# A change to a kernel

A Trainium2 kernel in Tile for eight cores. Each change is traced through the code before it is run; then its result is given, and at the end why.

## The inputs

From the reference program:

~~~python
kernel_name = 'mk_sandwich_d2_jaxref_r8_ad774d'
~~~

The reference program's inputs, by name, type and shape, before any split over the cores:

~~~text
L0_attn_hidden_states: bfloat16 [8, 256, 256]
L0_attn_w_qkv: bfloat16 [256, 768]
L0_attn_b_qkv: bfloat16 [768]
L0_attn_w_proj: bfloat16 [256, 256]
L0_attn_b_proj: bfloat16 [256]
L0_ffn_router_w: bfloat16 [256, 64]
L0_ffn_router_bias: bfloat16 [64]
L0_ffn_wg: bfloat16 [64, 256, 64]
L0_ffn_wu: bfloat16 [64, 256, 64]
L0_ffn_wd: bfloat16 [64, 64, 256]
L0_ffn_swg: bfloat16 [2, 256, 256]
L0_ffn_swu: bfloat16 [2, 256, 256]
L0_ffn_swd: bfloat16 [2, 256, 256]
L1_attn_W_in: bfloat16 [9248, 256]
L1_attn_conv_w: bfloat16 [512, 1, 4]
L1_attn_conv_b: bfloat16 [512]
L1_attn_A_log: bfloat16 [32]
L1_attn_D_param: bfloat16 [512]
L1_attn_dt_bias: bfloat16 [32]
L1_attn_W_out: bfloat16 [256, 512]
L1_ffn_W0: bfloat16 [1024, 256]
L1_ffn_bias0: bfloat16 [1024]
L1_ffn_W1: bfloat16 [256, 1024]
L1_ffn_bias1: bfloat16 [256]
~~~

## The kernel

This version passes the check below. Lines that stand in the diff are not repeated here, as marked.

~~~python
import math
import numpy as np
import ml_dtypes
from concourse import mybir
import concourse.bass as bass
BF = mybir.dt.bfloat16
F32 = mybir.dt.float32
ACTF = mybir.ActivationFunctionType
ALU = mybir.AluOpType
AX = mybir.AxisListType
def input_shard_spec():
    return {"L0_attn_hidden_states": (("core_a", "core_b", "hbm"), None, None)}
def _consts():
    bf = ml_dtypes.bfloat16
    ident = np.eye(128, dtype=np.float32)
    q = np.arange(128)
    mask = np.where(q[None, :] <= q[:, None], 0.0, -1.0e30).astype(np.float32)
    rows = np.zeros((2, 1280), np.float32)
    rows[0, 0:256] = 1.0
    rows[1, 0:256] = np.arange(256)
    slopes = np.float32([2.0 ** (-0.5 * (i + 1)) for i in range(16)])
    for h in range(16):
        r = slopes[h]
        for s in range(3):
            v = np.float32(np.asarray(r, bf))
            rows[0, 256 + 32 * h + 17 + s] = v
            r = np.float32(r - v)
            rows[1, 768 + 32 * h + 17 + s] = 1.0
        rows[0, 768 + 32 * h + 16] = 1.0
    eh = np.zeros((128, 32), np.float32)
    for s in range(3):
        for h in range(32):
            eh[32 * s + h, h] = 1.0
    big = np.concatenate([ident, mask, eh], axis=1).astype(bf)
    rows = rows.astype(bf)
    tri = (q[:, None] <= q[None, :]).astype(np.float32)
    tri2 = (q[:, None] > q[None, :]).astype(np.float32)
    return big, rows, np.concatenate([tri, tri2], axis=1).astype(np.float32)
def kernel(tc, ins, outs):
    nc = tc.nc
    out = outs[0]
    PE, V, A, G = nc.tensor, nc.vector, nc.scalar, nc.gpsimd
    cb_np, row_np, tri_np = _consts()
    row_d = nc.inline_tensor(row_np, name="kconst_row")
    cb_d = nc.inline_tensor(cb_np, name="kconst_bf")
    tri_d = nc.inline_tensor(tri_np, name="kconst_f32")
    def bcast(ap1d, n):
        return bass.AP(tensor=ap1d.tensor, offset=ap1d.offset, ap=[[0, 128], [1, n]])
    from contextlib import ExitStack
    with ExitStack() as es:
        wp = es.enter_context(tc.tile_pool(name="wp", bufs=1))
        sp = es.enter_context(tc.tile_pool(name="sp", bufs=2))
        sm = es.enter_context(tc.tile_pool(name="sm", bufs=2))
        rot = es.enter_context(tc.tile_pool(name="rot", bufs=4))
        pw = es.enter_context(tc.tile_pool(name="pw", bufs=4, space=bass.MemoryType.PSUM))
        pp = es.enter_context(tc.tile_pool(name="pp", bufs=1, space=bass.MemoryType.PSUM))
        pa = es.enter_context(tc.tile_pool(name="pa", bufs=2, space=bass.MemoryType.PSUM))
        def wk(dt=F32):
            return pw.tile([128, 512 if dt == F32 else 1024], dt, name="wk", tag="wk")
        def pk(t, dt=F32):
            return pp.tile([128, 512 if dt == F32 else 1024], dt, name=f"pk{t}", tag=f"pk{t}")
        def acc():
            return pa.tile([128, 512], F32, name="acc", tag="acc")
        x_in = ins["L0_attn_hidden_states"]
        cst = wp.tile([128, 288], BF, name="cst")
        rowc = wp.tile([128, 1280], BF, name="rowc")
        bA = wp.tile([128, 1024], BF, name="bA")
        wqkv = wp.tile([128, 2, 768], BF, name="wqkv")
        va = wp.tile([128, 2, 16, 17], BF, name="va")
        mhalf = wp.tile([128, 1], F32, name="mhalf")
        bB = wp.tile([128, 1824], BF, name="bB")
        zer = wp.tile([128, 272], BF, name="zer")
# ... lines 73 to 97 stand in the diff
        wproj = wp.tile([128, 2, 256], BF, name="wproj")
        nc.sync.dma_start(out=wproj[:], in_=ins["L0_attn_w_proj"].rearrange("(k p) n -> p k n", k=2))
        rw = wp.tile([128, 2, 64], BF, name="rw")
        nc.sync.dma_start(out=rw[:], in_=ins["L0_ffn_router_w"].rearrange("(p k) n -> p k n", k=2))
        rbias = wp.tile([128, 64], BF, name="rbias")
        nc.sync.dma_start(out=rbias[:], in_=bcast(ins["L0_ffn_router_bias"][:], 64))
        alog = wp.tile([128, 32], BF, name="alog")
        nc.sync.dma_start(out=alog[:], in_=bcast(ins["L1_attn_A_log"][:], 32))
        swg = wp.tile([128, 2, 2, 256], BF, name="swg")
        nc.sync.dma_start(out=swg[:], in_=ins["L0_ffn_swg"].rearrange("s (p k) f -> p s k f", k=2))
        swu = wp.tile([128, 2, 2, 256], BF, name="swu")
        nc.sync.dma_start(out=swu[:], in_=ins["L0_ffn_swu"].rearrange("s (p k) f -> p s k f", k=2))
        swd = wp.tile([128, 4, 256], BF, name="swd")
        nc.sync.dma_start(out=swd[:], in_=ins["L0_ffn_swd"].rearrange("s (m p) d -> p (s m) d", p=128))
        NCH = 8
        wg, wu, wd = [], [], []
        for c in range(NCH):
            a = wp.tile([128, 8, 2, 64], BF, name=f"wg{c}")
            nc.sync.dma_start(out=a[:], in_=ins["L0_ffn_wg"][8 * c:8 * c + 8].rearrange("e (p k) f -> p e k f", k=2))
            b = wp.tile([128, 8, 2, 64], BF, name=f"wu{c}")
            nc.sync.dma_start(out=b[:], in_=ins["L0_ffn_wu"][8 * c:8 * c + 8].rearrange("e (p k) f -> p e k f", k=2))
            d = wp.tile([128, 4, 256], BF, name=f"wd{c}")
            nc.sync.dma_start(out=d[:], in_=ins["L0_ffn_wd"][8 * c:8 * c + 8].rearrange("(m e) f d -> (e f) m d", e=2))
            wg.append(a)
            wu.append(b)
# ... lines 123 to 132 stand in the diff
        wvT = wp.tile([128, 2, 512], BF, name="wvT")
        nc.sync.dma_start_transpose(out=wvT[:], in_=Win[0:512, :])
        wgtT = wp.tile([128, 2, 512], BF, name="wgtT")
        nc.sync.dma_start_transpose(out=wgtT[:], in_=Win[512:1024, :])
        wdtT = wp.tile([128, 2, 32], BF, name="wdtT")
# ... lines 138 to 144 stand in the diff
            wBT.append(a)
            wCT.append(b)
        woT = wp.tile([128, 4, 256], BF, name="woT")
        nc.sync.dma_start_transpose(out=woT[:], in_=ins["L1_attn_W_out"][:, :])
        w0T = []
        w1T = []
        for k in range(2):
            a = wp.tile([128, 1, 1024], BF, name=f"w0T{k}")
            nc.sync.dma_start_transpose(out=a[:], in_=ins["L1_ffn_W0"][:, 128 * k:128 * k + 128])
            w0T.append(a[:, 0, :])
            a = wp.tile([128, 4, 256], BF, name=f"w1T{k}")
            nc.sync.dma_start_transpose(out=a[:], in_=ins["L1_ffn_W1"][:, 512 * k:512 * k + 512])
            w1T.append(a)
        for k in range(2):
            V.tensor_copy(wkp[:, k, :, 0:16], wqkv[:, k, 256:512].rearrange("p (h d) -> p h d", h=16))
            A.mul(wqp[:, k, :, 0:16], wqkv[:, k, 0:256].rearrange("p (h d) -> p h d", h=16), 1.0 / 16.0)
        V.tensor_copy(browk[0:1].rearrange("p (h c) -> p h c", h=16)[:, :, 0:16], bA[0:1, 256:512].rearrange("p (h d) -> p h d", h=16))
        A.mul(browq[0:1].rearrange("p (h c) -> p h c", h=16)[:, :, 0:16], bA[0:1, 0:256].rearrange("p (h d) -> p h d", h=16), 1.0 / 16.0)
# ... lines 163 to 171 stand in the diff
            st = sm.tile([128, 6], F32, name="st", tag="st", bufs=4)
            V.bn_stats(out=st[:], in_=src)
            mv = sm.tile([128, 2], F32, name="mv", tag="mv", bufs=4)
            V.bn_aggr(out=mv[:], in_=st[:])
            return mv, rstd(mv)
        def norm(src, dst):
            mv, rs = stats(src)
            V.tensor_scalar(dst, src, mv[:, 0:1], rs[:], op0=ALU.subtract, op1=ALU.mult)
# ... lines 180 to 188 stand in the diff
            n = len(src_aps)
            for i, s in enumerate(src_aps):
                PE.transpose(ps[:, 128 * i:128 * i + 128], s, ident)
            o = ps[:, 0:128 * n].rearrange("p (k n) -> p k n", k=n)
            if eng is A:
                A.copy(dst, o)
            else:
                V.tensor_copy(dst, o)
        def v4(ps):
# ... lines 198 to 212 stand in the diff
                        PE.matmul(o, w[:, k, 4 * m:4 * m + 4, :], xT[:, k, :], start=(k == 0), stop=False)
# ... lines 214 to 241 stand in the diff
                V.tensor_copy(dst, mx[0][:].rearrange("p a b -> p (a b)"))
            else:
                V.tensor_tensor(dst, mx[0][:].rearrange("p a b -> p (a b)"), mx[1][:].rearrange("p a b -> p (a b)"), op=ALU.min)
            ps = pk(t, BF)
            for m in range(4):
                PE.transpose(ps[:, 128 * m:128 * m + 128], npad[:, 128 * m:128 * m + 128], ident)
            q2 = sp.tile([128, 4, 128], BF, name="q2", tag="w1k", bufs=4)
            V.tensor_tensor(q2[:], qT[:, :, T], ps[:, 0:512].rearrange("p (a b) -> p a b", a=4), op=ALU.add)
            yield
            av = acc()
# ... lines 252 to 263 stand in the diff
                    p = rot.tile([128, 4, 128], BF, name="P", tag="P", bufs=7)
                    A.activation(p[:], v4(bks[i]), ACTF.Exp)
                    for m in range(4):
                        h = 4 * m + i
                        PE.matmul(av[:, 17 * h:17 * h + 17], p[:, m, :], va[:, kt, h, :], start=False, stop=True, skip_group_check=True)
                yield
            av3 = av[:, 0:272].rearrange("p (h d) -> p h d", h=16)
            ri = sm.tile([128, 16], F32, name="ri", tag="ri")
            V.reciprocal(ri[:], av3[:, :, 16])
            at = sp.tile([128, 256], BF, name="at", tag="at")
            V.tensor_tensor(at[:].rearrange("p (h d) -> p h d", h=16), av3[:, :, 0:16], ri[:].rearrange("p (h o) -> p h o", o=1).broadcast_to([128, 16, 16]), op=ALU.mult)
            aT = sp.tile([128, 2, 128], BF, name="aT", tag="xT", bufs=4)
            transT(t, [at[:, 0:128], at[:, 128:256]], aT[:], V)
            yield
            y = pk(t)
# ... lines 279 to 285 stand in the diff
            xn = sp.tile([128, 256], BF, name="xn2", tag="xn", bufs=3)
            norm(x1[:], xn[:])
            xn_k = xn[:].rearrange("p (n k) -> p k n", k=2)
            xT = sp.tile([128, 2, 128], BF, name="x2T", tag="xT", bufs=4)
            transT(t, [xn_k[:, 0, :], xn_k[:, 1, :]], xT[:], V)
            yield
            lg = pk(t)
            for k in range(2):
                PE.matmul(lg[:, 0:64], xT[:, k, :], rw[:, k, :], start=(k == 0), stop=(k == 1))
            sel = sm.tile([128, 64], F32, name="sel", tag="sel")
            V.tensor_tensor(sel[:], lg[:, 0:64], rbias[:], op=ALU.add)
            m8 = sm.tile([128, 8], F32, name="m8", tag="m8")
# ... lines 298 to 305 stand in the diff
            rsum = sm.tile([128, 1], F32, name="rsum", tag="rsum")
            V.reciprocal(rsum[:], ssum[:])
            cmb = sm.tile([128, 64], F32, name="cmb", tag="cmb")
            V.tensor_scalar(cmb[:], em[:], rsum[:], None, op0=ALU.mult)
            yield
            y = acc()
            order = [NCH] + list(range(NCH))
            hs = {}
            for ci in range(NCH + 2):
                if ci <= NCH:
                    c = order[ci]
                    g, u = wk(), wk()
                    for (ps, w, sw) in ((g, wg, swg), (u, wu, swu)):
                        for k in range(2):
                            rhs = w[c][:, :, k, :] if c < NCH else sw[:, :, k, :]
                            PE.matmul(ps[:], xT[:, k, :], rhs, start=(k == 0), stop=(k == 1))
                    sg = rot.tile([128, 512], BF, name="sg", tag="ra")
                    A.activation(sg[:], g[:], ACTF.Silu)
                    gu = rot.tile([128, 512], BF, name="gu", tag="rb")
                    V.tensor_tensor(gu[:], sg[:], u[:], op=ALU.mult)
                    if c < NCH:
                        h = rot.tile([128, 512], BF, name="h", tag="rc")
                        G.tensor_tensor(h[:].rearrange("p (e f) -> p e f", e=8), gu[:].rearrange("p (e f) -> p e f", e=8), cmb[:, 8 * c:8 * c + 8].rearrange("p (e o) -> p e o", o=1).broadcast_to([128, 8, 64]), op=ALU.mult)
                    else:
                        h = gu
                    hs[ci] = h
                if ci > 0:
                    c = order[ci - 1]
                    h = hs.pop(ci - 1)
                    hT = rot.tile([128, 4, 128], BF, name="hT", tag="P", bufs=7)
                    transT(t, [h[:, 128 * j:128 * j + 128] for j in range(4)], hT[:], A if ci % 2 else V)
                    for j in range(4):
                        rhs = wd[c][:, j, :] if c < NCH else swd[:, j, :]
                        PE.matmul(y[:, 0:256], hT[:, j, :], rhs, start=(ci == 1 and j == 0), stop=(ci == NCH + 1 and j == 3))
                if t == 0 and 2 <= ci:
                    j, k = (ci - 2) // 2, (ci - 2) % 2
                    G.tensor_tensor(wj[:, j, k, :], wvT[:, k, :], cw[:, :, j], op=ALU.mult)
                yield
# ... lines 344 to 352 stand in the diff
            norm(x2[:], xn[:])
            o0 = 3 + 128 * t
            transT(t, [xn[:, 0:128], xn[:, 128:256]], x3T[:, :, o0:o0 + 128], V)
            xt = [x3T[:, k, o0:o0 + 128] for k in range(2)]
            yield
            vps = wk()
            for j in range(4):
                for k in range(2):
# ... lines 361 to 383 stand in the diff
            V.scalar_tensor_tensor(dt[:], dps[:, 0:32], 0.0, l1[:], op0=ALU.max, op1=ALU.add)
            ld = sm.tile([128, 32], F32, name="ld", tag="ld")
            V.scalar_tensor_tensor(ld[:], dt[:], -1.0, aexp[:], op0=ALU.mult, op1=ALU.mult)
            yield
# ... lines 388 to 452 stand in the diff
                    M = rot.tile([128, 4, 128], BF, name="M", tag="P", bufs=7)
                    V.tensor_tensor(M[:], v4(cbp), L[:], op=ALU.mult)
                    if t == 1:
                        cop = wk()
                        for j in range(4):
                            PE.matmul(cop[:, 128 * j:128 * j + 128], BT0[g // 2][:, 4 * (g % 2) + j, :], CT[:, j, :], start=True, stop=True)
                        Mo = rot.tile([128, 4, 128], BF, name="Mo", tag="rc")
                        if g % 4 == 3:
                            A.copy(Mo[:], v4(cop))
                        else:
                            V.tensor_copy(Mo[:], v4(cop))
                    for j in range(4):
                        h = 4 * g + j
                        PE.matmul(Y[:, 16 * h:16 * h + 16], M[:, j, :], val[:, 16 * h:16 * h + 16], start=False, stop=True, skip_group_check=True)
                    if t == 1:
# ... lines 468 to 492 stand in the diff
            xn = sp.tile([128, 256], BF, name="xn4", tag="xn", bufs=3)
            norm(x3[:], xn[:])
            xT = sp.tile([128, 2, 128], BF, name="x4T", tag="xT", bufs=4)
            transT(t, [xn[:, 0:128], xn[:, 128:256]], xT[:], V)
            hT = []
            for g in range(2):
                yield
                ps = pk(t)
                for j in range(4):
                    n = 4 * g + j
                    o = ps[:, 128 * j:128 * j + 128]
                    for k in range(2):
                        PE.matmul(o, w0T[k][:, 128 * n:128 * n + 128], xT[:, k, :], start=(k == 0), stop=False)
                    PE.matmul(o, bB[:, 544 + 128 * n:544 + 128 * n + 128], onesrow, start=False, stop=True)
                hh = rot.tile([128, 4, 128], BF, name="hT", tag="P", bufs=7)
                A.activation(hh[:], v4(ps), ACTF.Gelu)
                hT.append(hh)
            yield
            y = pk(t)
            for n in range(8):
                PE.matmul(y[:, 0:256], hT[n // 4][:, n % 4, :], w1T[n // 4][:, n % 4, :], start=(n == 0), stop=False)
# ... lines 514 to 521 stand in the diff
            for _ in range(n):
                if next(g, "end") == "end":
                    return
        gens = {"a": [attn(0), attn(1)], "m": [moe(0), moe(1)], "s": [mamba(0), mamba(1)], "f": [ffn(0), ffn(1)]}
# ... lines 526 to 535 stand in the diff
                cc.remote_dma_broadcast_einops(every[t][:], mine[:, t], remote_sem=s, repeat="R p f -> S p R f")
            for t, s in ((0, s0), (1, s1)):
                cc.wait_inc(s, 16, acquire=[every[t][:]])
        for t in range(2):
            nc.sync.dma_start(out=out[:, 128 * t:128 * t + 128, :].rearrange("r p f -> p r f"), in_=every[t][:])
~~~

## The check

Each version is built for the chip and then run in the instruction-level simulator with its race detector on. The run must end, and the outputs must be finite and agree with the reference within bounds. A version can fail by a data race, a semaphore race, a deadlock, NaN or inf, wrong values, a read of memory that it has not written, or a refusal by the build. The simulator fills memory that was never written with NaN and refuses most reads of bytes that still belong to an earlier tile. Tile gives a tile its slot at its first write; tiles of one tag take their slots in the order in which the code first writes them, while other ready work may be reordered; a deadlock over slots is found when the kernel is built.

## Change 1, to the kernel above

~~~diff
--- before.py
+++ after.py
@@ -73,25 +73,23 @@
         wqp = wp.tile([128, 2, 16, 32], BF, name="wqp", tag="at_wqp")
         wkp = wp.tile([128, 2, 16, 32], BF, name="wkp", tag="at_wkp")
         npads = [wp.tile([128, 512], BF, name=f"npad{t}") for t in range(2)]
-        xb = [wp.tile([128, 256], BF, name=f"xb{t}") for t in range(2)]
-        nc.sync.dma_start(out=xb[0][:], in_=x_in[0, 0:128, :])
+        xball = wp.tile([128, 2, 256], BF, name="xball")
+        xb = [xball[:, t, :] for t in range(2)]
+        nc.sync.dma_start(out=xball[:], in_=x_in[0].rearrange("(t p) n -> p t n", t=2))
         nc.sync.dma_start(out=wqkv[:], in_=ins["L0_attn_w_qkv"].rearrange("(k p) n -> p k n", k=2))
         G.memset(mhalf[:], -0.5)
+        ecst = wp.tile([128, 64], F32, name="ecst")
+        G.memset(ecst[:], math.e)
         G.memset(rowc[:], 0.0)
         V.memset(wkp[:], 0.0)
-        G.memset(wqp[:], 0.0)
-        G.memset(bA[:], 0.0)
+        V.memset(bA[:], 0.0)
+        V.memset(wqp[:], 0.0)
         A.dma_start(out=cst[:], in_=cb_d[:, :])
         nc.sync.dma_start(out=rowc[0:2, :], in_=row_d[:, :])
         nc.sync.dma_start(out=bA[0:1, 0:768], in_=ins["L0_attn_b_qkv"].rearrange("(o n) -> o n", o=1))
-        A.dma_start(out=xb[1][:], in_=x_in[0, 128:256, :])
         nc.sync.dma_start(out=bA[0:1, 768:1024], in_=ins["L0_attn_b_proj"].rearrange("(o n) -> o n", o=1))
         A.preload_act_table_set("natural_log_exp_and_others")
-        G.memset(va[:], 1.0)
-        G.memset(zer[:], 0.0)
-        for t in range(2):
-            G.memset(npads[t][:], 0.0)
-        G.memset(bB[:], 0.0)
+        V.memset(zer[:], 0.0)
         ident, mask, eh = cst[:, 0:128], cst[:, 128:256], cst[:, 256:288]
         posrow, browq, browk = rowc[:, 0:256], rowc[:, 256:768], rowc[:, 768:1280]
         onesrow = rowc[:, 0:128]
@@ -123,10 +121,11 @@
             wd.append(d)
         tri = wp.tile([128, 256], F32, name="tri")
         nc.sync.dma_start(out=tri[:], in_=tri_d[:, :])
-        cw = wp.tile([128, 512, 4], BF, name="cw", tag="ev", bufs=2)
+        cw = wp.tile([128, 512, 4], BF, name="cw")
         nc.sync.dma_start(out=cw[:].rearrange("p a b -> p (a b)"), in_=bcast(ins["L1_attn_conv_w"][:, :, :].flatten(), 2048))
         Dbc = wp.tile([128, 512], BF, name="Dbc")
         nc.sync.dma_start(out=Dbc[:], in_=bcast(ins["L1_attn_D_param"][:], 512))
+        V.memset(bB[:], 0.0)
         for nm, o, n in (("L1_attn_conv_b", 0, 512), ("L1_attn_dt_bias", 512, 32), ("L1_ffn_bias0", 544, 1024), ("L1_ffn_bias1", 1568, 256)):
             nc.sync.dma_start(out=bB[0:1, o:o + n], in_=ins[nm].rearrange("(o n) -> o n", o=1))
         Win = ins["L1_attn_W_in"]
@@ -138,7 +137,7 @@
         nc.sync.dma_start_transpose(out=wdtT[:], in_=Win[9216:9248, :])
         wBT, wCT = [], []
         for c in range(4):
-            a = wp.tile([128, 2, 1024], BF, name=f"wBT{c}")
+            a = wp.tile([128, 2, 1024], BF, name=f"wBT{c}", tag=f"wBTt{c}")
             nc.sync.dma_start_transpose(out=a[:], in_=Win[1024 + 1024 * c:2048 + 1024 * c, :])
             b = wp.tile([128, 2, 1024], BF, name=f"wCT{c}")
             nc.sync.dma_start_transpose(out=b[:], in_=Win[5120 + 1024 * c:6144 + 1024 * c, :])
@@ -163,9 +162,9 @@
         qT = wp.tile([128, 4, 256], BF, name="qT", tag="at_qT")
         kT = wp.tile([128, 4, 256], BF, name="kT", tag="at_kT")
         def rstd(mv):
+            rs = sm.tile([128, 1], F32, name="rs", tag="rs", bufs=4)
             ve = sm.tile([128, 1], F32, name="ve", tag="ve", bufs=4)
             V.tensor_scalar(ve[:], mv[:, 1:2], 1e-5, None, op0=ALU.add)
-            rs = sm.tile([128, 1], F32, name="rs", tag="rs", bufs=4)
             G.tensor_tensor(rs[:], ve[:], mhalf[:], op=ALU.pow)
             return rs
         def stats(src):
@@ -180,9 +179,9 @@
         def post(y, xold, name):
             mv, rs = stats(y)
             tmp = sp.tile([128, 256], F32, name="lnt", tag="lnt")
-            V.tensor_scalar(tmp[:], y, mv[:, 0:1], rs[:], op0=ALU.subtract, op1=ALU.mult)
+            V.tensor_scalar(tmp[:], y, mv[:, 0:1], None, op0=ALU.subtract)
             xn = sp.tile([128, 256], F32, name=name, tag=name)
-            V.tensor_tensor(xn[:], tmp[:], xold, op=ALU.add)
+            V.scalar_tensor_tensor(xn[:], tmp[:], rs[:], xold, op0=ALU.mult, op1=ALU.add)
             return xn
         def transT(t, src_aps, dst, eng):
             ps = pk(t, BF)
@@ -198,15 +197,23 @@
             return ps[:].rearrange("p (a b) -> p a b", a=4)
         wj = wp.tile([128, 4, 2, 512], BF, name="wj")
         aexp = wp.tile([128, 32], F32, name="aexp")
-        A.activation(aexp[:], alog[:], ACTF.Exp)
         def attn(t):
             T = slice(128 * t, 128 * t + 128)
+            def banks(diag, lhs, rhs):
+                bks = [wk() for _ in range(4)]
+                if diag:
+                    for i in range(4):
+                        PE.matmul(v4(bks[i]), lhs, rhs.rearrange("p (o n) -> p o n", o=1).broadcast_to([128, 4, 128]), start=True, stop=True)
+                return bks
+            if t == 0:
+                b1 = banks(True, ident, mask)
             xn = sp.tile([128, 256], BF, name="xn1", tag="xn", bufs=3)
-            norm(xb[t][:], xn[:])
+            norm(xb[t], xn[:])
             xT = sp.tile([128, 2, 128], BF, name="x1T", tag="xT", bufs=4)
             transT(t, [xn[:, 0:128], xn[:, 128:256]], xT[:], V)
+            yield
             for (w, br, dst) in ((wkp, browk, kT), (wqp, browq, qT)):
-                ps = wk()
+                ps = pk(0 if w is wkp else 1)
                 for m in range(4):
                     o = ps[:, 128 * m:128 * m + 128]
                     for k in range(2):
@@ -214,28 +221,24 @@
                     PE.matmul(o, br[:, 128 * m:128 * m + 128], posrow[:, T], start=False, stop=True)
                 A.copy(dst[:, :, T], v4(ps))
                 yield
-            ps = pk(t)
-            for k in range(2):
-                PE.matmul(ps[:, 0:256], xT[:, k, :], wqkv[:, k, 512:768], start=(k == 0), stop=False)
-            PE.matmul(ps[:, 0:256], onesrow, bA[:, 512:768], start=False, stop=True)
-            A.copy(va[:, t, :, 0:16], ps[:, 0:256].rearrange("p (h d) -> p h d", h=16))
-            yield
             mx = []
             for kt in range(t + 1):
                 K = slice(128 * kt, 128 * kt + 128)
                 nm = sm.tile([128, 4, 4], F32, name="nm", tag="nm")
-                bks = [wk() for _ in range(4)]
-                if kt == t:
-                    for i in range(4):
-                        PE.matmul(v4(bks[i]), ident, mask.rearrange("p (o n) -> p o n", o=1).broadcast_to([128, 4, 128]), start=True, stop=True)
-                for m in range(4):
-                    for i in range(4):
+                bks = b1 if t == 0 else banks(kt == t, ident, mask)
+                for i in range(4):
+                    for m in range(4):
                         R = slice(32 * i, 32 * i + 32)
                         PE.matmul(bks[i][:, 128 * m:128 * m + 128], qT[R, m, T], kT[R, m, K], start=(kt != t), stop=True, skip_group_check=True)
                 for i in range(4):
                     V.tensor_reduce(nm[:, :, i], v4(bks[i]), axis=AX.X, op=ALU.max, negate=True)
                 mx.append(nm)
                 yield
+            ps = pk(t)
+            for k in range(2):
+                PE.matmul(ps[:, 0:256], xT[:, k, :], wqkv[:, k, 512:768], start=(k == 0), stop=False)
+            PE.matmul(ps[:, 0:256], onesrow, bA[:, 512:768], start=False, stop=True)
+            A.copy(va[:, t, :, 0:16], ps[:, 0:256].rearrange("p (h d) -> p h d", h=16))
             npad = npads[t]
             dst = npad[:].rearrange("p (a b) -> p a b", a=16)[:, :, 16]
             if t == 0:
@@ -252,12 +255,9 @@
             PE.matmul(av[:, 0:272], ident, zer[:], start=True, stop=True, skip_group_check=True)
             for kt in range(t + 1):
                 K = slice(128 * kt, 128 * kt + 128)
-                bks = [wk() for _ in range(4)]
-                if kt == t:
-                    for i in range(4):
-                        PE.matmul(v4(bks[i]), mask, ident.rearrange("p (o n) -> p o n", o=1).broadcast_to([128, 4, 128]), start=True, stop=True)
-                for m in range(4):
-                    for i in range(4):
+                bks = banks(kt == t, mask, ident)
+                for i in range(4):
+                    for m in range(4):
                         R = slice(32 * i, 32 * i + 32)
                         PE.matmul(bks[i][:, 128 * m:128 * m + 128], kT[R, m, K], q2[R, m, :], start=(kt != t), stop=True, skip_group_check=True)
                 for i in range(4):
@@ -279,7 +279,7 @@
             for k in range(2):
                 PE.matmul(y[:, 0:256], aT[:, k, :], wproj[:, k, :], start=(k == 0), stop=False)
             PE.matmul(y[:, 0:256], onesrow, bA[:, 768:1024], start=False, stop=True)
-            X1[t] = post(y[:, 0:256], xb[t][:], "x1")
+            X1[t] = post(y[:, 0:256], xb[t], "x1")
             yield
         def moe(t):
             x1 = X1[t]
@@ -298,8 +298,10 @@
             V.max(m8[:], sel[:])
             nmx = sm.tile([128, 1], F32, name="nmx", tag="nmx")
             V.tensor_reduce(nmx[:], lg[:, 0:64], axis=AX.X, op=ALU.max, negate=True)
+            ls = sm.tile([128, 64], F32, name="ls", tag="ls")
+            V.tensor_scalar(ls[:], lg[:, 0:64], nmx[:], None, op0=ALU.add)
             ee = sm.tile([128, 64], F32, name="ee", tag="ee")
-            A.activation(ee[:], lg[:, 0:64], ACTF.Exp, bias=nmx[:])
+            G.tensor_tensor(ee[:], ecst[:], ls[:], op=ALU.pow)
             em = sm.tile([128, 64], F32, name="em", tag="em")
             ssum = sm.tile([128, 1], F32, name="ssum", tag="ssum")
             V.scalar_tensor_tensor(em[:], sel[:], m8[:, 3:4], ee[:], op0=ALU.is_ge, op1=ALU.mult, accum_out=ssum[:])
@@ -344,9 +346,9 @@
             X2[t] = post(y[:, 0:256], x1[:], "x2")
             yield
         x3T = wp.tile([128, 2, 259], BF, name="x3T")
-        G.memset(x3T[:, :, 0:3], 0.0)
         BT0 = [wp.tile([128, 8, 128], BF, name=f"BT0_{i}", tag=f"at_{n}") for i, n in enumerate(("wqp", "wkp", "qT", "kT"))]
         mst = {}
+        c3s = [wp.tile([128, 128], BF, name=f"c3_{t}") for t in range(2)]
         def mamba(t):
             x2 = X2[t]
             xn = sp.tile([128, 256], BF, name="xn3", tag="xn", bufs=3)
@@ -361,23 +363,41 @@
                     PE.matmul(vps[:], x3T[:, k, 128 * t + j:128 * t + j + 128], wj[:, j, k, :], start=(j == 0 and k == 0), stop=False)
             PE.matmul(vps[:], onesrow, bB[:, 0:512], start=False, stop=True)
             val = sp.tile([128, 512], BF, name="val", tag="val")
-            A.activation(val[:], vps[:], ACTF.Silu)
-            yield
             gps = wk()
             for k in range(2):
                 PE.matmul(gps[:], xt[k], wgtT[:, k, :], start=(k == 0), stop=(k == 1))
             gate = sp.tile([128, 512], BF, name="gate", tag="gate")
-            A.activation(gate[:], gps[:], ACTF.Silu)
-            yield
             dps = pk(t)
             for k in range(2):
                 PE.matmul(dps[:, 0:32], xt[k], wdtT[:, k, :], start=(k == 0), stop=False)
             PE.matmul(dps[:, 0:32], onesrow, bB[:, 512:544], start=False, stop=True)
+            A.activation(val[:], vps[:], ACTF.Silu)
+            A.activation(gate[:], gps[:], ACTF.Silu)
+            ab = sm.tile([128, 32], F32, name="ab", tag="ab")
+            A.activation(ab[:], dps[:, 0:32], ACTF.Abs, scale=-1.0)
+            yield
+            stt = {}
+            def proj(g):
+                c, o = g // 2, 512 * (g % 2)
+                bp, cp = wk(), wk()
+                for (ps, w) in ((bp, wBT), (cp, wCT)):
+                    for j in range(4):
+                        for k in range(2):
+                            PE.matmul(ps[:, 128 * j:128 * j + 128], w[c][:, k, o + 128 * j:o + 128 * j + 128], xt[k], start=(k == 0), stop=(k == 1))
+                if t == 0:
+                    BT = BT0[g // 2][:, 4 * (g % 2):4 * (g % 2) + 4, :]
+                else:
+                    BT = rot.tile([128, 4, 128], BF, name="BT", tag="BT", bufs=3)[:]
+                A.copy(BT, v4(bp))
+                CT = rot.tile([128, 4, 128], BF, name="CT", tag="ra")
+                A.copy(CT[:], v4(cp))
+                stt[g] = (BT, CT)
             A.preload_act_table_set("natural_log_exp_and_others")
-            ab = sm.tile([128, 32], F32, name="ab", tag="ab")
-            A.activation(ab[:], dps[:, 0:32], ACTF.Abs)
             e1 = sm.tile([128, 32], F32, name="e1", tag="e1")
-            A.activation(e1[:], ab[:], ACTF.Exp, scale=-1.0)
+            nab = sm.tile([128, 32], F32, name="nab", tag="nab")
+            V.tensor_scalar(nab[:], ab[:], -1.0, None, op0=ALU.mult)
+            G.tensor_tensor(e1[:], ecst[:, 0:32], nab[:], op=ALU.pow)
+            proj(0)
             l1 = sm.tile([128, 32], F32, name="l1", tag="l1")
             A.activation(l1[:], e1[:], ACTF.Ln, bias=1.0)
             dt = sm.tile([128, 32], F32, name="dt", tag="dt")
@@ -388,65 +408,75 @@
             cps = pk(t)
             PE.matmul(cps[:, 0:32], tri[:, 0:128], ld[:], start=True, stop=True)
             PE.matmul(cps[:, 32:64], tri[:, 128:256], ld[:], start=True, stop=True)
-            cum = sm.tile([128, 32], F32, name="cum", tag="cum")
-            V.tensor_copy(cum[:], cps[:, 0:32])
-            c3 = sp.tile([128, 128], BF, name="c3", tag="c3")
-            G.memset(c3[:, 96:128], 0.0)
-            V.tensor_copy(c3[:, 0:32], cum[:])
+            cum = sm.tile([128, 64], F32, name="cum", tag="cum")
+            V.tensor_copy(cum[:], cps[:, 0:64])
+            c3 = c3s[t]
+            V.tensor_copy(c3[:, 0:32], cum[:, 0:32])
             r1 = sm.tile([128, 32], F32, name="r1", tag="r1")
-            V.tensor_tensor(r1[:], cum[:], c3[:, 0:32], op=ALU.subtract)
+            V.tensor_tensor(r1[:], cum[:, 0:32], c3[:, 0:32], op=ALU.subtract)
             V.tensor_copy(c3[:, 32:64], r1[:])
             V.tensor_tensor(c3[:, 64:96], r1[:], c3[:, 32:64], op=ALU.subtract)
             cT = sp.tile([128, 1, 128], BF, name="cumT", tag="cumT")
             transT(t, [c3[:]], cT[:], V)
+            cms = {}
+            def cmask(g):
+                cm = rot.tile([128, 4, 128], F32, name="cm", tag="cm", bufs=2)
+                G.affine_select(cm[:], cum[:, 4 * g:4 * g + 4].rearrange("p (h o) -> p h o", o=1).broadcast_to([128, 4, 128]), [[0, 4], [1, 128]], ALU.is_ge, 1.0e30, base=0, channel_multiplier=-1)
+                cms[g] = cm
+            cmask(0)
+            proj(1)
+            dv = sp.tile([128, 512], BF, name="dv", tag="w1k", bufs=4)
+            G.tensor_tensor(dv[:], val[:], Dbc[:], op=ALU.mult)
+            cmask(1)
             if t == 0:
                 es0 = sm.tile([128, 32], F32, name="es0", tag="es0")
-                A.activation(es0[:], cps[:, 32:64], ACTF.Exp)
+                G.tensor_tensor(es0[:], ecst[:, 0:32], cum[:, 32:64], op=ALU.pow)
                 vs = wp.tile([128, 512], BF, name="vs")
                 V.tensor_tensor(vs[:].rearrange("p (h d) -> p h d", h=32), val[:].rearrange("p (h d) -> p h d", h=32), es0[:].rearrange("p (h o) -> p h o", o=1).broadcast_to([128, 32, 16]), op=ALU.mult)
                 mst["vs"] = vs
             else:
                 ec = sm.tile([128, 32], F32, name="ec", tag="ec")
-                A.activation(ec[:], cum[:], ACTF.Exp)
-            dv = sp.tile([128, 512], BF, name="dv", tag="w1k", bufs=4)
-            G.tensor_tensor(dv[:], val[:], Dbc[:], op=ALU.mult)
+                G.tensor_tensor(ec[:], ecst[:, 0:32], cum[:, 0:32], op=ALU.pow)
             yield
             Y = acc()
             PE.matmul(Y[:], ident, dv[:], start=True, stop=True, skip_group_check=True)
             if t == 1:
                 Yo = acc()
                 PE.matmul(Yo[:], ident, zer[:, 0:1].broadcast_to([128, 512]), start=True, stop=True, skip_group_check=True)
-            st = {}
+            Ls = {}
+            yTs = []
+            def half(q):
+                C = slice(256 * q, 256 * q + 256)
+                yg = sp.tile([128, 256], BF, name="yg", tag="yg")
+                if t == 0:
+                    V.tensor_tensor(yg[:], Y[:, C], gate[:, C], op=ALU.mult)
+                else:
+                    y1 = sp.tile([128, 256], F32, name="y1", tag="y1", bufs=1)
+                    V.tensor_tensor(y1[:].rearrange("p (h d) -> p h d", h=16), Yo[:, C].rearrange("p (h d) -> p h d", h=16), ec[:, 16 * q:16 * q + 16].rearrange("p (h o) -> p h o", o=1).broadcast_to([128, 16, 16]), op=ALU.mult)
+                    y2 = sp.tile([128, 256], F32, name="y2", tag="y2", bufs=1)
+                    V.tensor_tensor(y2[:], Y[:, C], y1[:], op=ALU.add)
+                    V.tensor_tensor(yg[:], y2[:], gate[:, C], op=ALU.mult)
+                yT = sp.tile([128, 2, 128], BF, name="yT", tag="yT", bufs=4)
+                transT(t, [yg[:, 0:128], yg[:, 128:256]], yT[:], V)
+                yTs.append(yT)
             for gi in range(9):
                 if gi < 8:
                     g = gi
-                    c, o = g // 2, 512 * (g % 2)
-                    bp, cp = wk(), wk()
-                    for (ps, w) in ((bp, wBT), (cp, wCT)):
-                        for j in range(4):
-                            for k in range(2):
-                                PE.matmul(ps[:, 128 * j:128 * j + 128], w[c][:, k, o + 128 * j:o + 128 * j + 128], xt[k], start=(k == 0), stop=(k == 1))
-                    if t == 0:
-                        BT = BT0[g // 2][:, 4 * (g % 2):4 * (g % 2) + 4, :]
-                    else:
-                        BT = rot.tile([128, 4, 128], BF, name="BT", tag="BT", bufs=3)[:]
-                    A.copy(BT, v4(bp))
-                    CT = rot.tile([128, 4, 128], BF, name="CT", tag="ra")
-                    A.copy(CT[:], v4(cp))
                     db = pk(t)
                     for j in range(4):
                         h = 4 * g + j
                         PE.matmul(db[:, 128 * j:128 * j + 128], eh[:, h:h + 1].broadcast_to([128, 128]), cT[:, 0, :], start=True, stop=True)
                     df = rot.tile([128, 4, 128], F32, name="df", tag="df", bufs=2)
-                    cm = rot.tile([128, 4, 128], F32, name="cm", tag="cm", bufs=2)
-                    G.affine_select(cm[:], cum[:, 4 * g:4 * g + 4].rearrange("p (h o) -> p h o", o=1).broadcast_to([128, 4, 128]), [[0, 4], [1, 128]], ALU.is_ge, 1.0e30, base=0, channel_multiplier=-1)
-                    V.tensor_tensor(df[:], v4(db), cm[:], op=ALU.subtract)
+                    V.tensor_tensor(df[:], v4(db), cms.pop(g)[:], op=ALU.subtract)
+                    if g + 2 < 8:
+                        cmask(g + 2)
                     L = rot.tile([128, 4, 128], BF, name="L", tag="rb")
                     A.activation(L[:], df[:], ACTF.Exp)
-                    st[g] = (BT, CT, L)
+                    Ls[g] = L
                 if gi > 0:
                     g = gi - 1
-                    BT, CT, L = st.pop(g)
+                    BT, CT = stt.pop(g)
+                    L = Ls.pop(g)
                     cbp = wk()
                     for j in range(4):
                         PE.matmul(cbp[:, 128 * j:128 * j + 128], BT[:, j, :], CT[:, j, :], start=True, stop=True)
@@ -468,25 +498,17 @@
                         for j in range(4):
                             h = 4 * g + j
                             PE.matmul(Yo[:, 16 * h:16 * h + 16], Mo[:, j, :], mst["vs"][:, 16 * h:16 * h + 16], start=False, stop=True, skip_group_check=True)
+                if gi + 2 < 8:
+                    proj(gi + 2)
+                if gi in (4, 8):
+                    half(gi // 4 - 1)
                 yield
-            yg = sp.tile([128, 512], BF, name="yg", tag="w1k", bufs=4)
-            if t == 0:
-                V.tensor_tensor(yg[:], Y[:], gate[:], op=ALU.mult)
-            else:
-                y1 = sp.tile([128, 512], F32, name="y1", tag="y1", bufs=1)
-                V.tensor_tensor(y1[:].rearrange("p (h d) -> p h d", h=32), Yo[:].rearrange("p (h d) -> p h d", h=32), ec[:].rearrange("p (h o) -> p h o", o=1).broadcast_to([128, 32, 16]), op=ALU.mult)
-                y2 = sp.tile([128, 512], F32, name="y2", tag="y2", bufs=1)
-                V.tensor_tensor(y2[:], Y[:], y1[:], op=ALU.add)
-                V.tensor_tensor(yg[:], y2[:], gate[:], op=ALU.mult)
-            yT = sp.tile([128, 4, 128], BF, name="yT", tag="w1k", bufs=4)
-            transT(t, [yg[:, 128 * i:128 * i + 128] for i in range(4)], yT[:], V)
-            yield
             yo = pk(t)
             for i in range(4):
-                PE.matmul(yo[:, 0:256], yT[:, i, :], woT[:, i, :], start=(i == 0), stop=(i == 3))
+                PE.matmul(yo[:, 0:256], yTs[i // 2][:, i % 2, :], woT[:, i, :], start=(i == 0), stop=(i == 3))
             X3[t] = post(yo[:, 0:256], x2[:], "x3")
             yield
-        every = [wp.tile([128, 8, 256], BF, name=f"every{t}", tag="ev", bufs=2) for t in range(2)]
+        every = [wp.tile([128, 8, 256], BF, name=f"every{t}", tag=f"wBTt{t}") for t in range(2)]
         mine = wp.tile([128, 2, 256], BF, name="mine")
         def ffn(t):
             x3 = X3[t]
@@ -514,8 +536,8 @@
             PE.matmul(y[:, 0:256], onesrow, bB[:, 1568:1824], start=False, stop=True)
             mv, rs = stats(y[:, 0:256])
             tmp = sp.tile([128, 256], F32, name="lnt", tag="lnt")
-            V.tensor_scalar(tmp[:], y[:, 0:256], mv[:, 0:1], rs[:], op0=ALU.subtract, op1=ALU.mult)
-            V.tensor_tensor(mine[:, t, :], tmp[:], x3[:], op=ALU.add)
+            V.tensor_scalar(tmp[:], y[:, 0:256], mv[:, 0:1], None, op0=ALU.subtract)
+            V.scalar_tensor_tensor(mine[:, t, :], tmp[:], rs[:], x3[:], op0=ALU.mult, op1=ALU.add)
             yield
         X1, X2, X3 = {}, {}, {}
         def run(g, n=1000):
@@ -526,10 +548,19 @@
         def go(spec):
             for w in spec.split():
                 run(gens[w[0]]["AB".index(w[1])], int(w[2:] or 1))
-        go("aA1 aA2 aB1 aA2 aB2 aA1 aB1 aA1 aB1 aB1 aA1 aB1 aA1 mA2 aB1 mA1 aB1 mA1 aB1 mA1 aB1 mB1 mA1 mB1 mA1")
-        go("mA1 mB1 mA1 mB1 mA1 mB1 mA1 mB1 mA9 mB1 sA1 mB1 sA2 mB1 mB1 sA1 mB1 mB9")
-        go("sA1 sA2 sB1 sA1 sB2 sA2 sB1 sA2 sB1 sA9")
-        go("sB3 fA1 sB3 fA1 sB9 fA9 fB9")
+        with tc.manual_schedule(engines={mybir.EngineType.Activation, mybir.EngineType.Pool}):
+            go("aA1 aB1")
+            G.memset(va[:], 1.0)
+            for t in range(2):
+                G.memset(npads[t][:], 0.0)
+            G.memset(x3T[:, :, 0:3], 0.0)
+            for t in range(2):
+                G.memset(c3s[t][:, 96:128], 0.0)
+            A.activation(aexp[:], alog[:], ACTF.Exp)
+            go("aA3 aB2 aB1 aA2 aB1 aA1 aB1 aA1 mA1 aB1 mA1 aB1 mA1 aB1 mA1 aB1 mB1 mA1 mB1")
+            go("mA1 mB1 mA1 mB1 mA1 mB1 mA1 mB1 mA1 mB1 mA1 mB1 mA9 mB1 sA1 mB1 mB1 sA1 mB1 mB9")
+            go("sA1 sB1 sA2 sB1 sA2 sB1 sA1 sB1 sA9")
+            go("sB7 fA1 sB1 fA1 sB9 fA9 fB9")
         with tc.collective(replica_groups=[list(range(8))], shared_outs=[every[0][:], every[1][:]], sems=2) as cc:
             s0, s1 = cc.sems
             for t, s in ((0, s0), (1, s1)):
~~~

### Trace

1. The hunks, in order.
- Setup: `xb` becomes two slices of one `xball` tile loaded by one DMA. `ecst` is new, memsets of `bA`, `wqp`, `zer` move to V, and those of `va`, `npads`, `bB` move later.
- `cw` leaves tag `ev`; `wBT{c}` takes tag `wBTt{c}`, later shared with `every{t}`.
- `rstd`: the `rs` tile call moves ahead of `ve`; `post` and the end of `ffn`: the rs multiply moves into `scalar_tensor_tensor`.
- `attn`: `banks`, early `b1` (four `wk` banks), K/Q projections into pk0/pk1, V projection later.
- `moe`: Exp becomes a Pool `pow` on SBUF tile `ls`.
- `mamba`: `proj` and `cmask` become lookaheads, `cum` widens to 64, `c3s` is persistent, and `half` splits the output gating.
- Driver: `tc.manual_schedule` for Activation and Pool, and new `go` strings.

2. Setup. Does `xball` get the right rows? `"(t p) n -> p t n"` with t=2 puts row 128t+p at `[p, t, :]`, and `xb[t]` reads exactly that. `V.memset(bB[:], 0.0)` stands before the four DMAs into row 0, and `bA` and `wqp` are zeroed before their partial writes. `c3s[t][:, 96:128]`, `npads`, `va` and the three edge columns of `x3T` are all memset right after `go("aA1 aB1")`. Neither of those two steps reads them: each ends at the yield after `transT`. These close.

3. Arithmetic. `post`: (y − mean)·rs + xold equals the old value. `ecst` holds e, so `pow(ecst, ls)` is exp(logit − max). `es0` reads `cum[:, 32:64]`, copied from `cps[:, 0:64]`, so Pool reads SBUF only; the Trainium skill's PSUM page says that GpSimd cannot touch PSUM. Shapes `[128,32]` and `[128,64]` match. `e1` uses `nab` = −|x|, the old exponent. By the formulas no value changes.

4. Shared slots of `every`. `wBTt0` and `wBTt1` hold 2·1024·2 = 4096 bytes per partition, and `every` needs 8·256·2 = 4096. The readers of `wBT[0]` and `wBT[1]` are `proj(0..3)` of both t, all written before the collective. The passing code already recycled a slot for `every` through `ev`. What the collective signals for `shared_outs` is not printed, but nothing printed breaks the order.

5. PSUM in `attn`. `b1` fills all four `wk` slots in aA1. Does anything need a fifth before release? K and Q now use `pk(0)` and `pk(1)`, and the next `wk` user is aB's `banks(False, …)`. That comes after aA3, whose `tensor_reduce` calls release `b1`. No circular need arises there.

6. `half`. It runs at gi 4 and 8, after group gi−1 has been accumulated: heads 0–15 fill columns 0–255 when gi=4. `gi // 4 - 1` gives 0 and 1. `yTs[i // 2][:, i % 2, :]` covers the same four blocks, and tag `yT` has 4 slots. Correct.

7. Where do the two mamba generators stand under the new order? Yields of `mamba`: y1 after `xt`, y2 after `ab`, y3 after `ld`, y4 after `es0`/`ec`, y5..y13 for gi=0..8, y14 after `post`. The second `go` string holds two sA1, so A stands at y2. The third is "sA1 sB1 sA2 sB1 sA2 sB1 sA1 sB1 sA9". A goes to y3, y4 and gi0, gi1 and gi2, then gi3. B goes to y1, y2, y3, y4. Then sA9 runs A from gi4 to its end, and B's gi0 comes only with "sB7".

8. Tag `ra` (CT, 4 slots). After A's gi3 the live tiles are A3, A4, A5 and B0, so B1's `A.copy(CT[:], v4(cp))` must wait. Does A3's release need later ACT work? Its only reader is the `cbp` matmul at A's gi4, whose operands BT0 and CT A3 are already written. A `wk` slot is free beside B1's bp and cp. PE is not among the manually scheduled engines, so it can run. A6 then waits for cbp(A4) and A7 for cbp(A5), in the same way. With slots taken from a free pool, this tag only stalls.

9. Tag `cm` (`bufs=2`). Writers are `G.affine_select(cm[:], …)` on Pool; the one reader is `V.tensor_tensor(df[:], v4(db), cms.pop(g)[:], …)`. In code order:
- A's y4: cm A0, A1.
- gi0: df A0 reads A0, then `cmask(2)`. gi1, gi2, gi3 likewise leave cm A4 and A5 live, with df A0..A3 done.
- B's y4: `cmask(0)` and `cmask(1)` of B, that is cm B0 and B1.
- A's gi4: df A4, then `cmask(6)`.

Can B0 and B1 get slots? df A4 frees A4: db A4 is in pk0, and its `df` slot was freed by the Exp of L2. So B0 takes that slot. df A5 follows after `half(0)` has used pk0, needing only L3, which ACT has done. So B1 takes the slot of A5. Both slots now hold B's masks.

10. Can cm A6 get a slot? B0's reader is df B0, at B's gi0, which the code reaches only in "sB7", after all of A. Could V run df B0 early, being outside the manual set? `df` is also one tag with `bufs=2`, and tiles of one tag are first written in code order: df A4, A5, A6, A7, then B0. Thus df B0 follows df A6. df A6 reads cm A6, cm A6 needs the slot of B0 or B1, and those are released by df B0 and df B1. The cycle closes.

11. Could Pool write cm A6 before cm B0 and so escape? Pool is under `manual_schedule` and the tag has the same order, so B0 and B1 precede A6. In the old code `cm` was written next to its own `df`, so no mask of one generator was held across the other's steps; this hold is new. BT (`bufs=3`) belongs to B alone: B0 and B1 are live, and B2 follows only in gi0, so it adds no cycle.

12. Weighing. Steps 2 to 6 found no race, no unwritten read and no wrong value, and SBUF does not grow in total: `cw` and `every` together drop 4096 bytes, and `y1` and `y2` drop 2048, against additions of 4352. Step 8 only stalls. The cycle over the `cm` and `df` slots holds on every schedule that keeps tag order, so the forecast is that the build stops with a deadlock over slots while scheduling A's `cmask(6)`. The remaining doubt is whether the scheduler could somehow admit df B0 ahead of df A6.

Verdict before the run: it deadlocks (chance of passing: 6 in 100).

### Result

The version deadlocked.

~~~text
concourse.bass_interp.DeadlockException: Deadlock detected!
Tile every1_266 (needed by I-2340, InstRemoteDMABroadcastHostgenTriggerAnt from kernel.py::564) is waiting for a slot of tag 'wBTt1' of pool 'wp' (bufs=1); all of that tag's slots are held by wBT1_226.
Tile acc_1761 (needed by I-1762, InstMatmult from kernel.py::445) is waiting for a slot of tag 'acc' (without tag= or offset=, a tile's tag is its name) of pool 'pa' (bufs=2); all of that tag's slots are held by acc_1312, acc_1759.
Tile pk0_1704 (needed by I-1705, InstMatmult from kernel.py::468) is waiting for a slot of tag 'pk0' (without tag= or offset=, a tile's tag is its name) of pool 'pp' (bufs=1); all of that tag's slots are held by pk0_1684.
Tile cm_1594 (needed by I-1595, InstTensorScalarAffineSelect from kernel.py::424) is waiting for a slot of tag 'cm' (without tag= or offset=, a tile's tag is its name) of pool 'rot' (bufs=2); all of that tag's slots are held by cm_1553, cm_1581.
Tile pk1_1798 (needed by I-1799, InstMatmult from kernel.py::468) is waiting for a slot of tag 'pk1' (without tag= or offset=, a tile's tag is its name) of pool 'pp' (bufs=1); all of that tag's slots are held by pk1_1763.
Tile wk_1811 (needed by I-1812, InstMatmult from kernel.py::482) is waiting for a slot of tag 'wk' (without tag= or offset=, a tile's tag is its name) of pool 'pw' (bufs=4); all of that tag's slots are held by wk_1713, wk_1724, wk_1776, wk_1777.
If the tiles on a line above must be live at the same time, raise bufs= for their tag or give some of them another tag.
Core 0, ins I-1649, InstRegisterMove from kernel.py::424 deadlocked waiting for instruction I-1595, InstTensorScalarAffineSelect from kernel.py::424 to start in instruction I-1649
Core 0, ins I-1647, InstTensorScalarAffineSelect from kernel.py::424 deadlocked waiting for instruction I-1649, InstRegisterMove from kernel.py::424 to start in instruction I-1647
[cut]
~~~

## Trying a fix

Steps 9 to 11 found it. By the order of the numbers, cm_1553 and cm_1581 are B's masks 0 and 1, and cm_1594 is A's mask 6 from `cmask(g + 2)`. The repair must keep B's masks out of the two slots until A's last mask is written. Issuing both masks behind the `yield` does so without SBUF space.

~~~diff
--- before.py
+++ after.py
@@ -424,9 +424,7 @@
                 G.affine_select(cm[:], cum[:, 4 * g:4 * g + 4].rearrange("p (h o) -> p h o", o=1).broadcast_to([128, 4, 128]), [[0, 4], [1, 128]], ALU.is_ge, 1.0e30, base=0, channel_multiplier=-1)
                 cms[g] = cm
-            cmask(0)
             proj(1)
             dv = sp.tile([128, 512], BF, name="dv", tag="w1k", bufs=4)
             G.tensor_tensor(dv[:], val[:], Dbc[:], op=ALU.mult)
-            cmask(1)
             if t == 0:
                 es0 = sm.tile([128, 32], F32, name="es0", tag="es0")
@@ -439,4 +437,6 @@
                 G.tensor_tensor(ec[:], ecst[:, 0:32], cum[:, 0:32], op=ALU.pow)
             yield
+            cmask(0)
+            cmask(1)
             Y = acc()
             PE.matmul(Y[:], ident, dv[:], start=True, stop=True, skip_group_check=True)
~~~

The first two masks now belong to the gi=0 step, so the tag order is A0 to A7, then B0 to B7, and each new mask waits only for a `df` of its own generator. No tile grows. B's CT 1 still waits in tag `ra` for A's `cbp` of group 3, which has a free `wk` slot. Left over is a fault behind the deadlock, such as a race or a collective over the `wBTt` slots; that seems less likely than a pass. Chance of passing: 85 in 100.

The patched version passed the check.

The run confirms that the order is now free of the slot cycle; the patched version was not run on a chip. The patch cures the fault. It gives up B's first two masks ahead of A's last groups. In both generators it puts both masks behind the `pow`, and mask 0 behind `dv` as well; mask 1 stood behind `dv` already. "waits only for a `df` of its own generator" is false: B's masks 0 and 1 reuse slots that A's last `df` reads release. "must keep B's masks out of the two slots until A's last mask is written" is stricter than the cycle needs: by the code, B's mask 0 alone would leave the other slot to A's masks 6 and 7, each freed by a `df` of A. That order was not run. A `cm` tag per generator, 4096 bytes per partition more, would break the cycle too, but only with SBUF freed elsewhere; it was not run either.

## Why change 1 failed

The deciding rule, stated with the check, is that tiles of one tag are first written in code order. It binds twice: in `cm` B's two masks precede A's mask 6, and in `df` their readers follow A's.

The passing kernel wrote `cm` directly before its own `df`, so no mask was held across the other generator's steps.

On a chip. The build stops while the instructions are being ordered, so no program exists and nothing reaches a chip.

The trace in hindsight. The forecast was right, and by the real cause: steps 9 and 10, with step 11 shutting the way round.

Step 7 is false in a count that does no harm: "The second `go` string holds two sA1" and "The third is "sA1 sB1 …"". The calls run "aA1 aB1", "aA3 …", "mA1 …", "sA1 sB1 …", so these are the third and fourth.

The result settles step 12's doubt: B's df 0 was not let in ahead of A's df 6. Step 8's claim that `ra` only stalls agrees with the message, which has no `ra` line among its slot lines, and with the patched version, which passes with `ra` unchanged.

To carry over. When a lookahead write is added to a pool tag shared by two interleaved generators, list that tag's first writes in driver order and check that the reader which frees each slot can run without the write that waits for the slot. A reader that stands later in the code only stalls the write, as in `ra`, unless it depends on that write or on work held behind it, be it by data, by slots and their tag order, by a fixed engine order or otherwise. Follow the reader's own tag as well, here `df`.
